# A change to a kernel

A Trainium2 kernel in raw Bass. Each change is traced through the code before it is run; then its result is given, and at the end why.

## The inputs

From the reference program:

~~~python
kernel_name = 'mk_sandwich_d1_jaxref_r8_f4ca7e'
~~~

The reference program's inputs, by name, type and shape:

~~~text
L0_attn_x: float32 [8, 512, 128]
L0_attn_w_q: float32 [16, 64, 128]
L0_attn_w_k: float32 [16, 64, 128]
L0_attn_w_v: float32 [16, 64, 128]
L0_attn_w_o: float32 [1024, 128]
L0_ffn_wqkv: float32 [2, 128, 1536]
L0_ffn_q_scale: float32 [2, 64]
L0_ffn_k_scale: float32 [2, 64]
L0_ffn_wo: float32 [2, 512, 128]
L0_ffn_ln_g: float32 [2, 128]
L0_ffn_ln_b: float32 [2, 128]
L0_ffn_w1: float32 [2, 128, 682]
L0_ffn_b1: float32 [2, 682]
L0_ffn_w2: float32 [2, 341, 128]
L0_ffn_b2: float32 [2, 128]
~~~

## The kernel

This version passes the check below. Parts that the changes do not touch are left out, as marked.

~~~python
from contextlib import ExitStack
import numpy as np
import concourse.bass as bass
from concourse import mybir
F32 = mybir.dt.float32
F32R = mybir.dt.float32r
F16 = mybir.dt.float16
BF16 = mybir.dt.bfloat16
ALU = mybir.AluOpType
ACT = mybir.ActivationFunctionType
AX = mybir.AxisListType
P = 128
BATCH, T, C = 8, 512, 128
NT = T // P
# ... lines 15 to 17 left out
LH, LD = 8, 64
# ... lines 19 to 80 left out
def batch_at(s, k):
    return [s + k] if 0 <= s + k < BATCH else []
# ... lines 83 to 85 left out
def sandwich(nc, x, w_q, w_k, w_v, w_o, wqkv, q_scale, k_scale, wo, ln_g, ln_b, w1, b1, w2, b2,
             ident_c, causal_c, band_c, rope_cos_c, rope_sin_c, out):
    ctx = ExitStack()
    with ctx:
        def sb(name, shape, dt=F32):
            return ctx.enter_context(nc.sbuf_tensor(name, shape, dt))
# ... lines 92 to 116 left out
        xh = sb("xh", [P, NT, C])
# ... lines 118 to 144 left out
        work = sb("work", [P, 4096])
        sq, rot_b = (work[:, 2 * INNER * n:2 * INNER * (n + 1)] for n in range(2))
        qk = [work[:, 2 * INNER * (2 + n):2 * INNER * (3 + n)] for n in range(2)]
        ssq, ssqc, rnorm = sb("ssq", [P, 2 * LH]), sb("ssqc", [P, 2 * LH]), sb("rnorm", [P, 2 * LH])
        lnt, root0 = sb("lnt", [P, 2 * LH]), sb("root0", [P, 2 * LH])
        newt = [sb(f"newt{n}", [P, 2 * LH]) for n in range(3)]
        xtb = [xt, [sb(f"xtb_{s}", [P, T], F32R) for s in ("hi", "lo")]]
        flat = bigs[:, :, :].rearrange("p a n -> p (a n)")
        qz = flat[:, 0:16 * GAP].rearrange("p (r a c n) -> p r a c n", r=2, a=2, c=LPAIRS)
        kz = flat[:, 16 * GAP:16 * GAP + 8 * KEYS].rearrange("p (a c n) -> p a c n", a=2, c=LPAIRS)
        va = sb("lva", [P, NT, 2, LH, LROW], F16)
        vsh = sb("vsh", [P, NT, 2, LH, LROW], F16)
        lprob = sb("lprob", [P, 3, LPAIRS, P])
        lparts = sb("lparts", [P, 2, 2 * INNER], F16)
        lpt = [sb(f"lpt{n}", [P, 2 * LPAIRS, P], F16) for n in range(3)]
        lneg = sb("lneg", [P, 4, LPAIRS])
        linv = sb("linv", [P, 2, 4])
        osb = ysb[:, :, :, :, :].rearrange("p a j e n -> p a (j e n)")
        ot = [mid[n][:, :].rearrange("p (c t) -> p c t", c=LPAIRS) for n in range(2)]
        hs = sb("hs", [P, 3, NT, C])
        cstats, cmv, cvare, cneg = sb("cstats", [P, NT, 6]), sb("cmv", [P, NT, 2]), sb("cvare", [P, NT]), sb("cneg", [P, NT])
        croot, cbias = sb("croot", [P, 2, NT]), sb("cbias", [P, 2, NT])
        dstats, dmv, dvare, dneg = sb("dstats", [P, NT, 6]), sb("dmv", [P, NT, 2]), sb("dvare", [P, NT]), sb("dneg", [P, NT])
        droot, dbias = sb("droot", [P, 2, NT]), sb("dbias", [P, 2, NT])
        gel = work[:, 0:1024].rearrange("p (a n) -> p a n", a=2)
        ugl = work[:, SCORES:SCORES + 1024].rearrange("p (a n) -> p a n", a=2)
        ut = [[flat[:, CHUNKS * T * (2 * r + n):CHUNKS * T * (2 * r + n + 1)].rearrange("p (c t) -> p c t", c=CHUNKS) for n in range(2)]
              for r in range(2)]
        phase, held = sem("phase"), sem("held")
        s_qk, s_x0, s_rope = sem("qk_loaded"), sem("x0_loaded"), sem("rope_loaded")
        s_x, s_const, s_weights, s_out = sem("x_loaded"), sem("const_loaded"), sem("weights_loaded"), sem("out_stored")
        s_lw = sem("layer_weights_loaded")
        pre_pe, pre_act, pre_dve, pre_pool = sem("pre_pe"), sem("pre_act"), sem("pre_dve"), sem("pre_pool")
        lay_pe, lay_act, lay_dve = sem("lay_pe"), sem("lay_act"), sem("lay_dve")
        n_step, n_rstd, xh_ready = sem("n_step"), sem("n_rstd"), sem("xh_ready")
        t_ps, t_hi, t_done = sem("turn_ps"), sem("turn_hi"), sem("turn_done")
        z_ps, z_hi, z_lo = sem("z_ps"), sem("z_hi"), sem("z_lo")
        s_ps, s_max, s_exp = sem("scores_ps"), sem("scores_max"), sem("probs_ready")
        p_hi, p_lo = sem("probs_hi"), sem("probs_lo")
        p_turned = [sem(f"probs_turned{n}") for n in range(3)]
        ones_ready = sem("ones_ready")
        y_ps, rinv_ready, y_norm = sem("y_ps"), sem("rinv_ready"), sem("y_norm")
        a_ps, a_sb = sem("a_ps"), sem("a_sb")
        e_step, e_rstd, e_norm = sem("e_step"), sem("e_rstd"), sem("e_norm")
        b_x_hi, b_x_lo = sem("b_x_hi"), sem("b_x_lo")
# ... lines 190 to 202 left out
        c_step, c_root, c_normed = sem("c_step"), sem("c_root"), sem("c_normed")
        ct_ps, ct_hi, ct_lo = sem("ct_ps"), sem("ct_hi"), sem("ct_lo")
        cg_ps, ca_ps, c_gel, c_u = sem("cg_ps"), sem("ca_ps"), sem("c_gel"), sem("c_u")
        cu_hi, cu_lo = sem("cu_hi"), sem("cu_lo")
        co_ps, co_sb, co_back, c_x = sem("co_ps"), sem("co_sb"), sem("co_back"), sem("c_x")
        d_step, d_root, d_normed, d_out = sem("d_step"), sem("d_root"), sem("d_normed"), sem("d_out")
# ... lines 209 to 231 left out
        def _(sp):
# ... lines 233 to 289 left out
            def c_place_rows(l, b):
                i, first = l * BATCH + b, slice(NT * b, NT * b + NT)
                sp.wait_ge(five_done, FIVE[("back", i)] + 1)
                if i >= 3:
                    sp.wait_ge(c_normed, NT * (i - 2))
                rows, loaded = hs[:, i % 3, :, :], c_rows[i % 3]
# ... lines 296 to 321 left out
        def _(pool):
# ... lines 323 to 327 left out
            def a_root(step, at, m, v, r, root, n):
                pool.wait_ge(step, at)
                pool.tensor_scalar(v[:, :], m[:, :, 1], EPS, None, ALU.add).then_inc(root, 1)
# ... lines 331 to 333 left out
            def a_normed(src, dst, m, r, done):
                for j in range(NT):
                    pool.tensor_scalar(dst(j), src(j), m[:, j, 0:1], r[:, j:j + 1],
                                       ALU.subtract, ALU.mult).then_inc(done, 1)
            def a_first_norm(b):
                a_root(n_step, 2 * NT * (b + 1), mv0, vare0, rstd0, n_rstd, b + 1)
                a_normed(lambda j: x1[:, NT * b + j, :], lambda j: xh[:, j, :], mv0, rstd0, xh_ready)
            a_first_norm(0)
            for g in range(SLOTS):
# ... lines 343 to 352 left out
                if s == 7 and b >= 1:
# ... lines 354 to 357 left out
                    pool.tensor_tensor(x1[:, here, :], x1[:, here, :], xn[:, :, :], ALU.add).then_inc(e_norm, 1)
# ... lines 359 to 377 left out
            def b_add(g):
                pool.wait_ge(b_squared, g + 1)
                squares = sq.rearrange("p (h d) -> p h d", d=LD)
                pool.tensor_tensor(squares[:, :, 0:LD // 2], squares[:, :, 0:LD // 2], squares[:, :, LD // 2:],
                                   ALU.add).then_inc(b_added, 1)
# ... lines 383 to 387 left out
            def b_rotate(g):
                pool.wait_ge(b_turned_a, g + 1)
                pool.wait_ge(b_turned_b, 2 * g + 2)
                pool.tensor_tensor(qk[g % 2], qk[g % 2], rot_b, ALU.add).then_inc(b_rotated, 1)
            def b_refine(g):
                pool.wait_ge(b_root0, g + 1)
                pool.tensor_tensor(newt[0][:, :], root0[:, :], root0[:, :], ALU.mult).then_inc(b_newton, 1)
                pool.wait_ge(b_newton, 4 * g + 1)
                pool.tensor_tensor(newt[1][:, :], newt[0][:, :], ssqc[:, :], ALU.mult).then_inc(b_newton, 1)
                pool.wait_ge(b_newton, 4 * g + 2)
                pool.tensor_scalar(newt[2][:, :], newt[1][:, :], -0.5, 1.5, ALU.mult, ALU.add).then_inc(b_newton, 1)
# ... lines 399 to 401 left out
                pool.tensor_tensor(rnorm[:, :], root0[:, :], newt[2][:, :], ALU.mult).then_inc(b_newton, 1)
            def b_scale(g):
# ... lines 404 to 406 left out
                pool.tensor_tensor(v, v, rnorm[:, :, None].to_broadcast([P, 2 * LH, LD]), ALU.mult).then_inc(b_scaled, 1)
            def c_copy(l, b):
                i = l * BATCH + b
                pool.wait_ge(five_done, FIVE[("back", i)] + 1)
                if i >= 3:
                    pool.wait_ge(c_normed, NT * (i - 2))
                pool.tensor_copy(hs[:, i % 3, :, 0:C // 2], xf[:, NT * b:NT * b + NT, 0:C // 2]).then_inc(c_copied, 1)
            def inverse_root(done, n, m, v, neg, r, bias):
                pool.tensor_scalar(v[:, :], m[:, :, 1], EPS, None, ALU.add).then_inc(done, 1)
                pool.tensor_scalar(neg[:, :], m[:, :, 0], -1.0, None, ALU.mult).then_inc(done, 1)
                pool.wait_ge(done, 4 * n + 2)
                pool.tensor_tensor(r, v[:, :], mhalf[:, 0:NT], ALU.pow).then_inc(done, 1)
                pool.wait_ge(done, 4 * n + 3)
                pool.tensor_tensor(bias, neg[:, :], r, ALU.mult).then_inc(done, 1)
            def c_inverse_root(l, b):
                i = l * BATCH + b
                pool.wait_ge(c_step, 2 * NT * (i + 1))
                if i >= 2:
                    pool.wait_ge(c_normed, NT * (i - 1))
                if i:
                    pool.wait_ge(c_root, 4 * i)
                inverse_root(c_root, i, cmv, cvare, cneg, croot[:, i % 2, :], cbias[:, i % 2, :])
            def d_inverse_root(b):
                pool.wait_ge(d_step, 2 * NT * (b + 1))
                if b >= 2:
                    pool.wait_ge(d_normed, NT * (b - 1))
                if b:
                    pool.wait_ge(d_root, 4 * b)
                inverse_root(d_root, b, dmv, dvare, dneg, droot[:, b % 2, :], dbias[:, b % 2, :])
            def c_low(l, b, n):
                i, rows = l * BATCH + b, HC[n][1]
                m = CHUNKS * i + n
                pool.wait_ge(cu_hi, m + 1)
                pool.tensor_tensor(ut[i % 2][1][0:rows, n, :], ugl[0:rows, m % 2, :],
                                   ut[i % 2][0][0:rows, n, :].bitcast(F32), ALU.subtract).then_inc(cu_lo, 1)
            barrier(pool, 3)
            for l in range(DEPTH):
                if l:
                    pool.wait_ge(co_ps, BATCH * l)
                    zero_keys()
                for s in LSLOTS:
                    for t in tile_at(s, 2):
                        b_rotate(l * TILES + t)
                        b_clamp(l * TILES + t)
                    for t in tile_at(s, 0):
                        b_low(l, t, 0)
                    for t in tile_at(s, 2):
                        b_refine(l * TILES + t)
                        b_scale(l * TILES + t)
                    for t in tile_at(s, 0):
                        b_low(l, t, 1)
                    for t in tile_at(s, 3):
                        b_add(l * TILES + t)
# ... lines 460 to 485 stand in the diff
                return act.activation(dst, src, ACT.Copy)
            act.wait_ge(s_qk, 48)
            copy(ident16[:, :], ident[:, :]).then_inc(pre_act, 1)
            act.wait_ge(s_const, 32)
            act.wait_ge(s_weights, 32)
            copy(causal[:, :], raw_causal).then_inc(pre_act, 1)
            copy(band[:, :, :, :], raw_band.rearrange("p (a n) -> p a n", a=2)[:, :, None, :].to_broadcast([P, 2, LPAIRS, P])).then_inc(pre_act, 1)
            copy(wog[0][:, :, :], raw_o).then_inc(pre_act, 1)
            for n in range(4):
                act.wait_ge(pre_pe, n + 1)
                act.activation(mh[0][:, 4 * n:4 * n + 4, :].rearrange("p h c -> p (h c)"), bank[n][:, :],
                               ACT.Copy, scale=DK ** -0.5).then_inc(pre_act, 1)
            for n in range(2):
                act.wait_ge(pre_pe, n + 5)
                copy(wv[0][:, 512 * n:512 * n + 512], bank[4 + n][:, :]).then_inc(pre_act, 1)
            barrier(act, 1)
            def a_exp(g, j):
                n = NT * g + j
# ... lines 504 to 506 left out
                act.activation(prob[g % 2][:, SO[j]:SO[j] + SW[j]], bank[n % 3][:, 0:SW[j]], ACT.Exp,
                               bias=negmax[:, g % 2, j:j + 1]).then_inc(s_exp, 1)
# ... lines 509 to 554 left out
            def b_soft(l, t, e):
# ... lines 556 to 559 left out
                for c in range(LPAIRS):
                    act.activation(lprob[:, u % 3, c, :], bank[u % 4][:, P * c:P * c + P], ACT.Exp,
                                   bias=lneg[:, u % 4, c:c + 1]).then_inc(b_exp, 1)
# ... lines 563 to 574 left out
            def b_root(g):
# ... lines 576 to 580 left out
                act.activation(root0[:, :], lnt[:, :], ACT.Exp, scale=-0.5).then_inc(b_root0, 1)
# ... lines 582 to 603 left out
                    copy(va[:, n % NT, 0, :, 0:LD], bank[5][:, :].rearrange("p (h n) -> p h n", h=LH)).then_inc(five_hi, 1)
                elif kind == "ot":
                    j = n % NT
                    copy(ot[0][:, :, P * j:P * j + P], bank[5][:, :].rearrange("p (c n) -> p c n", c=LPAIRS)).then_inc(five_hi, 1)
                else:
                    copy(tail[:, :], bank[5][:, :]).then_inc(five_done, 1)
            def attention_weights(l, n):
                if l:
                    act.wait_ge(five_ps, FIVE[("v", TILES * l - 1)] + 1)
                    act.wait_ge(wide_ps, WIDE[("qk", TILES * l - 1)] + 1)
                    act.wait_ge(five_ps, FIVE[("o", BATCH * l - 1)] + 1)
                if n < 3:
                    copy(wl[0][:, INNER * n:INNER * n + INNER], raw_qkv[:, INNER * n:INNER * n + INNER]).then_inc(lay_act, 1)
                else:
                    copy(wol[0][:, :, :], raw_wo).then_inc(lay_act, 1)
            def feed_weights(l):
                if l:
                    act.wait_ge(ca_ps, CHUNKS * BATCH * l)
                    act.wait_ge(co_ps, BATCH * l)
# ... lines 623 to 636 stand in the diff
                copy(xtb[i % 2][0][:, :], wide[:, T:]).then_inc(ct_hi, 1)
            def c_gelu(l, b, n):
                i, rows = l * BATCH + b, HC[n][1]
                m = CHUNKS * i + n
                act.wait_ge(cg_ps, m + 1)
                act.activation(gel[0:rows, m % 2, :], bank[2 * (m % 2)][0:rows, :], ACT.Gelu,
                               bias=b1f[0:rows, 3 + n:4 + n]).then_inc(c_gel, 1)
            def c_high(l, b, n):
# ... lines 645 to 650 stand in the diff
                act.wait_ge(co_ps, i + 1)
                if i:
                    act.wait_ge(co_back, i)
                act.activation(tail[:, :], bank[4][:, :], ACT.Identity, bias=b2c[:, l:l + 1]).then_inc(co_sb, 1)
            def d_norm(b):
                act.wait_ge(d_root, 4 * (b + 1))
                for j in range(NT):
                    t = xf[:, NT * b + j, :]
                    act.activation(t, t, ACT.Identity, bias=dbias[:, b % 2, j:j + 1],
                                   scale=droot[:, b % 2, j:j + 1]).then_inc(d_normed, 1)
            act.wait_ge(s_lw, 16 * 21)
            for n in range(ATTENTION_COPIES):
                attention_weights(0, n)
            feed_weights(0)
            act.preload_act_table_set("natural_log_exp_and_others")
            barrier(act, 3)
            for l in range(DEPTH):
                if l:
                    act.preload_act_table_set("natural_log_exp_and_others")
                for s in LSLOTS:
# ... lines 671 to 675 left out
                        b_root(l * TILES + t)
                    for t in tile_at(s, 0):
                        b_soft(l, t, 1)
                    for t in tile_at(s, 4, 0):
                        b_five(("x", l * BATCH + t // NT))
                    for t in tile_at(s, 0):
                        b_high(l, t, 1)
                    for t in tile_at(s, 3):
                        b_square(l * TILES + t)
                    for t in tile_at(s, -1):
                        b_five(("ot", l * TILES + t))
                    for t in tile_at(s, 2):
                        b_queries(l * TILES + t)
                        b_keys(l * TILES + t)
                    for t in tile_at(s, 1):
                        b_soft(l, t, 0)
                    for t in tile_at(s, -1, NT - 1):
                        b_five(("o", l * BATCH + t // NT))
                    if l and s == 0:
# ... lines 695 to 739 stand in the diff
            dve.wait_ge(pre_act, 4)
            dve.tensor_tensor(wog[1][:, :, :], raw_o, wog[0][:, :, :].bitcast(F32), ALU.subtract).then_inc(pre_dve, 1)
            for n in range(4):
                dve.wait_ge(pre_act, n + 5)
                dve.scalar_tensor_tensor(mh[1][:, 4 * n:4 * n + 4, :].rearrange("p h c -> p (h c)"), bank[n][:, :],
                                         DK ** -0.5, mh[0][:, 4 * n:4 * n + 4, :].rearrange("p h c -> p (h c)").bitcast(F32),
                                         ALU.mult, ALU.subtract).then_inc(pre_dve, 1)
            for n in range(2):
                dve.wait_ge(pre_act, n + 9)
                dve.tensor_tensor(wv[1][:, 512 * n:512 * n + 512], bank[4 + n][:, :],
                                  wv[0][:, 512 * n:512 * n + 512].bitcast(F32), ALU.subtract).then_inc(pre_dve, 1)
            dve.wait_ge(s_x0, 16)
            barrier(dve, 1)
            def low(dst, full, high):
                return dve.tensor_tensor(dst, full, high.bitcast(F32) if high.dtype == F32R else high, ALU.subtract)
            def a_max(g, j):
                n = NT * g + j
                dve.wait_ge(s_ps, n + 1)
                dve.tensor_reduce(negmax[:, g % 2, j:j + 1], bank[n % 3][:, 0:SW[j]], AX.X, ALU.max,
# ... lines 759 to 762 left out
            def a_norm(p):
# ... lines 764 to 767 left out
                dve.tensor_tensor(ysb[:, p % 2, :, :, :].rearrange("p j e n -> p e j n"), y[:, :, :, 0:DK],
                                  rinv[:, :, :, None].to_broadcast([P, 2, NT, DK]), ALU.mult).then_inc(y_norm, 1)
# ... lines 770 to 788 left out
            def a_aggregate(step, n, stat, m):
                dve.wait_ge(step, n)
                for j in range(NT):
                    dve.bn_aggr(m[:, j, :], stat[:, j, :]).then_inc(step, 1)
# ... lines 793 to 843 left out
            def b_rot_a(g):
# ... lines 845 to 847 left out
                dve.tensor_tensor(ra[g % 2], src, table(g, 0, 0, LD), ALU.mult).then_inc(b_turned_a, 1)
            def b_rot_b(g):
# ... lines 850 to 852 left out
                dve.tensor_tensor(rb[:, :, :, 0:half], src[:, :, :, half:LD], table(g, 1, 0, half),
                                  ALU.mult).then_inc(b_turned_b, 1)
                dve.tensor_tensor(rb[:, :, :, half:LD], src[:, :, :, 0:half], table(g, 1, half, LD),
                                  ALU.mult).then_inc(b_turned_b, 1)
            def b_sum(g):
# ... lines 858 to 861 left out
                dve.tensor_reduce(ssq[:, :], squares[:, :, 0:LD // 2], AX.X, ALU.add).then_inc(b_summed, 1)
# ... lines 863 to 876 left out
            def b_normed(l, t, e):
# ... lines 878 to 885 left out
                dve.tensor_tensor(osb[:, g % 2, :].rearrange("p (c e n) -> p c e n", c=LPAIRS, e=2)[:, :, e, :],
                                  y[:, :, 0:LD], linv[:, e, :, None].to_broadcast([P, LPAIRS, LD]), ALU.mult).then_inc(b_norm, 1)
            def b_five(use):
                kind, n = use
                if kind == "back":
                    dve.wait_ge(five_ps, FIVE[use] + 1)
                    here = slice(NT * (n % BATCH), NT * (n % BATCH) + NT)
                    dve.tensor_tensor(xf[:, here, :], bank[5][:, :].rearrange("p (j c) -> p j c", j=NT),
                                      xf[:, here, :], ALU.add).then_inc(five_done, 1)
# ... lines 895 to 908 left out
            def attention_table(l, n):
# ... lines 910 to 912 left out
                dve.tensor_tensor(ropes[:, f, j, :, :], rope[:, f, j, :, :], qks[:, f, :, :], ALU.mult).then_inc(lay_dve, 1)
# ... lines 914 to 920 left out
            def feed_weights(l):
# ... lines 922 to 924 left out
                dve.scalar_tensor_tensor(w1l[1][:, :], raw_w1, cols_raw[:, 0:1], w1l[0][:, :].bitcast(F32),
                                         ALU.mult, ALU.subtract).then_inc(lay_dve, 1)
# ... lines 927 to 931 left out
                for c0, r in ((0, P), (2, HC[2][1])):
                    w = 2 if c0 == 0 else 1
                    dve.tensor_tensor(b1f[0:r, :].rearrange("p (a c) -> p a c", a=2)[:, :, c0:c0 + w],
                                      bank[4][0:r, 0:6].rearrange("p (a c) -> p a c", a=2)[:, :, c0:c0 + w],
                                      cols_raw[0:r, 3:9].rearrange("p (a c) -> p a c", a=2)[:, :, c0:c0 + w],
                                      ALU.add).then_inc(lay_dve, 1)
            def column_ahead(n):
                for t in xtb[n]:
                    dve.memset(t[DK:P, 0:1].bitcast(F32), 0.0).then_inc(pre_dve, 1)
            def c_stats(l, b):
                i = l * BATCH + b
                dve.wait_ge(c_copied, i + 1)
                dve.wait_ge(c_rows[i % 3], 32 * (i // 3 + 1))
                if i:
                    dve.wait_ge(c_step, 2 * NT * i)
                for j in range(NT):
                    dve.bn_stats(cstats[:, j, :], hs[:, i % 3, j, :]).then_inc(c_step, 1)
                dve.wait_ge(c_step, 2 * NT * i + NT)
                if i:
# ... lines 951 to 956 stand in the diff
                low(xtb[i % 2][1][:, :], wide[:, T:], xtb[i % 2][0][:, :]).then_inc(ct_lo, 1)
            def c_gate(l, b, n):
                i, rows = l * BATCH + b, HC[n][1]
                m = CHUNKS * i + n
                dve.wait_ge(c_gel, m + 1)
                dve.wait_ge(ca_ps, m + 1)
                if m >= 2:
                    dve.wait_ge(cu_lo, m - 1)
                dve.scalar_tensor_tensor(ugl[0:rows, m % 2, :], bank[2 * (m % 2) + 1][0:rows, :], b1f[0:rows, n:n + 1],
                                         gel[0:rows, m % 2, :], ALU.add, ALU.mult).then_inc(c_u, 1)
            def c_add(l, b):
                i, here = l * BATCH + b, slice(NT * b, NT * b + NT)
                dve.wait_ge(co_back, i + 1)
                dve.tensor_tensor(xf[:, here, :], wide[:, 0:T].rearrange("p (j c) -> p j c", j=NT),
                                  xf[:, here, :], ALU.add).then_inc(c_x, 1)
            def d_stats(b):
                dve.wait_ge(c_x, (DEPTH - 1) * BATCH + b + 1)
                if b:
                    dve.wait_ge(d_step, 2 * NT * b)
                for j in range(NT):
                    dve.bn_stats(dstats[:, j, :], xf[:, NT * b + j, :]).then_inc(d_step, 1)
                dve.wait_ge(d_step, 2 * NT * b + NT)
                if b:
                    dve.wait_ge(d_root, 4 * b)
                for j in range(NT):
                    dve.bn_aggr(dmv[:, j, :], dstats[:, j, :]).then_inc(d_step, 1)
            def d_add(b):
                here = slice(NT * b, NT * b + NT)
                dve.wait_ge(d_normed, NT * (b + 1))
                dve.tensor_tensor(x1[:, here, :], x1[:, here, :], xf[:, here, :], ALU.add).then_inc(d_out, 1)
            dve.memset(hs[0:1, :, 0:1, C // 2:], 0.0).then_inc(pre_dve, 1)
            dve.wait_ge(s_rope, 32)
            dve.wait_ge(s_lw, 16 * 21)
            for n in range(2 * NT):
                attention_table(0, n)
            for n in range(ATTENTION_COPIES):
                attention_weights(0, n)
            feed_weights(0)
            for n in range(2):
                column_ahead(n)
            barrier(dve, 3)
            for l in range(DEPTH):
                if l:
                    dve.wait_ge(cu_lo, CHUNKS * BATCH * l)
                    dve.wait_ge(ca_ps, CHUNKS * BATCH * l)
                    for n in range(2):
                        column_ahead(n)
                    dve.wait_ge(lay_dve, LAYER_STEPS * l + ATTENTION_STEPS)
# ... lines 1005 to 1013 left out
                        b_rot_a(l * TILES + t)
                    for t in tile_at(s, -1):
                        b_normed(l, t, 1)
                    for t in tile_at(s, -2, NT - 1):
                        b_five(("back", l * BATCH + t // NT))
                    for t in tile_at(s, 4, 0):
                        b_five(("x", l * BATCH + t // NT))
                    for t in tile_at(s, 1):
                        b_neg(l, t, 0)
                        b_neg(l, t, 1)
                    for t in tile_at(s, -1):
                        b_five(("ot", l * TILES + t))
                    for t in tile_at(s, 2):
                        b_queries(l * TILES + t)
                        b_keys(l * TILES + t)
                    if l and s == 0:
                        feed_weights(l)
                for s in CSLOTS:
                    if l + 1 < DEPTH:
# ... lines 1033 to 1045 stand in the diff
                            dve.wait_ge(s_lw, (l + 2) * 16 * 21)
                        if 0 <= s < NT:
                            attention_table(l + 1, 2 * s)
                            attention_table(l + 1, 2 * s + 1)
# ... lines 1050 to 1070 stand in the diff
            for n in range(4):
                for k in range(4):
                    h = 4 * n + k
                    mm = pe.matmul(bank[n][:, P * k:P * k + P], raw_q[:, h, :], raw_k[:, h, :], start=True, stop=True)
                mm.then_inc(pre_pe, 1)
            pe.wait_ge(s_weights, 32)
            for n in range(2):
                for k in range(4):
                    mm = pe.transpose(bank[4 + n][:, P * k:P * k + P], raw_v[:, 4 * n + k, :], ident[:, :])
                mm.then_inc(pre_pe, 1)
            barrier(pe, 1)
            def a_z(g):
                if g:
                    pe.wait_ge(z_lo, g)
                if g % H == 0:
                    pe.wait_ge(t_done, TURN[("x", g // H)] + 1)
                three(pe, bank[5][:, :], cut(mh, lambda t: t[:, g % H, :]),
                      cut(xta[g // H % 2], lambda t: t[:, :])).then_inc(z_ps, 1)
            def a_scores(g, j):
# ... lines 1090 to 1113 left out
            def a_turned(use):
# ... lines 1115 to 1128 left out
                else:
                    for j in range(NT):
                        src = {"y": lambda: ysb[:, use[1] % 2, j, :, :].rearrange("p e n -> p (e n)"),
                               "x": lambda: xh[:, j, :],
# ... lines 1133 to 1280 left out
            def c_turn(l, b):
                i = l * BATCH + b
                pe.wait_ge(c_normed, NT * (i + 1))
                if b == 0:
                    pe.wait_ge(b_qk_lo, 2 * TILES * (l + 1))
                if i:
                    pe.wait_ge(ct_lo, i)
                for j in range(NT):
                    mm = pe.transpose(wide[:, T + P * j:T + P * j + P], xh[:, j, :], ident[:, :])
                mm.then_inc(ct_ps, 1)
            def c_in(l, b, n):
                i, (r0, rows) = l * BATCH + b, HC[n]
                m = CHUNKS * i + n
                if n == 0:
                    pe.wait_ge(ct_lo, i + 1)
                if b == n == 0:
                    pe.wait_ge(b_exp, 2 * LPAIRS * TILES * (l + 1))
                    pe.wait_ge(lay_dve, LAYER_STEPS * (l + 1))
                if m >= 2:
                    pe.wait_ge(c_u, m - 1)
                for gate, done in ((1, cg_ps), (0, ca_ps)):
                    acc = bank[2 * (m % 2) + 1 - gate][0:rows, :]
                    three(pe, acc, cut(w1l, lambda t: t[:, HID * gate + r0:HID * gate + r0 + rows]),
                          cut(xtb[i % 2], lambda t: t[:, :])).then_inc(done, 1)
            def c_out(l, b):
                i = l * BATCH + b
                if b == 0:
                    pe.wait_ge(b_norm, 2 * TILES * (l + 1))
                if i:
                    pe.wait_ge(co_sb, i)
                for n in range(CHUNKS):
                    rows = HC[n][1]
                    pe.wait_ge(cu_lo, CHUNKS * i + n + 1)
                    mm = three(pe, bank[4][:, :], cut(w2l, lambda t: t[0:rows, n, :]),
                               cut(ut[i % 2], lambda t: t[0:rows, n, :]), start=n == 0, stop=n == CHUNKS - 1)
                mm.then_inc(co_ps, 1)
            def c_back(l, b):
                i = l * BATCH + b
                pe.wait_ge(co_sb, i + 1)
                if i:
                    pe.wait_ge(c_x, i)
                for j in range(NT):
                    mm = pe.transpose(wide[:, P * j:P * j + P], tail[:, P * j:P * j + P], ident[:, :])
                mm.then_inc(co_back, 1)
            feed_bias(0)
            barrier(pe, 3)
            for l in range(DEPTH):
                for s in LSLOTS:
                    if l and s == -1:
                        feed_bias(l)
                    for t in tile_at(s, 1):
                        b_turn(l, t)
                    for t in tile_at(s, -2, NT - 1):
                        b_five(("o", l * BATCH + t // NT))
                    for t in tile_at(s, -1):
                        b_pv(l, t, 0)
                    for t in tile_at(s, 1):
                        b_five(("v", l * TILES + t))
                    for t in tile_at(s, 3):
                        b_qk(l, t)
                    for t in tile_at(s, -1):
                        b_pv(l, t, 1)
                    for t in tile_at(s, 4, 0):
                        b_five(("x", l * BATCH + t // NT))
                    for t in tile_at(s, -2, NT - 1):
                        b_five(("back", l * BATCH + t // NT))
                    for t in tile_at(s, 1):
                        b_scores(l, t)
                    for t in tile_at(s, -1):
# ... lines 1350 to 1370 stand in the diff
                            c_out(l, b)
# ... lines 1372 to 1377 stand in the diff
    t = np.arange(T, dtype=f)
    freqs = t[:, None] * (f(1.0) / f(10000.0) ** (half / f(LD)))[None, :]
    power = (t - T // 2) / f(WINDOW // 2)
    scale = ((half + f(0.4 * LD)) / f(1.4 * LD))[None, :] ** power[:, None]
    both = lambda a: np.concatenate([a, a], axis=-1)
    cos, sin, scale = both(np.cos(freqs)), both(np.sin(freqs)), both(scale)
    sin[:, :LD // 2] *= -1
    return [np.stack([a * scale * f(8.0), a / scale], axis=1).astype(f) for a in (cos, sin)]
def constants():
    i, r = np.arange(P)[:, None], np.arange(P)[None, :]
    causal = np.where(np.arange(P)[None, :] > i, MASKED, 0.0).astype(np.float32)
    inside = (r >= i % LD) & (r <= i % LD + WINDOW)
    band = [np.where(a, 0.0, MASKED).astype(np.float32) for a in (inside & ((i >= LD) | (r >= LD)), inside)]
    cos, sin = rope_tables()
    return {"ident": np.eye(P, dtype=np.float32), "causal": causal, "band": np.concatenate(band, axis=1),
            "rope_cos": cos, "rope_sin": sin}
_INS = ["L0_attn_x", "L0_attn_w_q", "L0_attn_w_k", "L0_attn_w_v", "L0_attn_w_o", "L0_ffn_wqkv", "L0_ffn_q_scale",
        "L0_ffn_k_scale", "L0_ffn_wo", "L0_ffn_ln_g", "L0_ffn_ln_b", "L0_ffn_w1", "L0_ffn_b1", "L0_ffn_w2", "L0_ffn_b2"]
# ... lines 1396 to 1409 left out
~~~

## The check

Each version is built for the chip and then run in the instruction-level simulator with its race detector on. The run must end, and the outputs must be finite and agree with the reference within bounds. A version can fail by a data race, a semaphore race, a deadlock, NaN or inf, wrong values, a read of memory that it has not written, or a refusal by the build. The simulator fills memory that was never written with NaN and refuses most reads of bytes that still belong to an earlier tile.

## Change 1, to the kernel above

~~~diff
--- before.py
+++ after.py
@@ -460,26 +460,26 @@
                 for s in CSLOTS:
                     if l + 1 < DEPTH:
                         for b in batch_at(s, -1):
+                            c_low(l, b, 1)
                             c_low(l, b, 2)
+                        for b in batch_at(s, 4):
+                            c_copy(l, b)
                         for b in batch_at(s, 0):
                             c_low(l, b, 0)
-                            c_low(l, b, 1)
-                        for b in batch_at(s, 4):
-                            c_copy(l, b)
                         for b in batch_at(s, 3):
                             c_inverse_root(l, b)
                     else:
-                        for b in batch_at(s, -1):
+                        for b in batch_at(s, 1):
+                            c_inverse_root(l, b)
+                        for b in batch_at(s, -2):
                             c_low(l, b, 1)
                             c_low(l, b, 2)
-                        for b in batch_at(s, -3):
-                            d_inverse_root(b)
+                        for b in batch_at(s, -1):
+                            c_low(l, b, 0)
                         for b in batch_at(s, 4):
                             c_copy(l, b)
-                        for b in batch_at(s, 3):
-                            c_inverse_root(l, b)
-                        for b in batch_at(s, 0):
-                            c_low(l, b, 0)
+                        for b in batch_at(s, -4):
+                            d_inverse_root(b)
         @block.scalar
         def _(act):
             def copy(dst, src):
@@ -623,14 +623,6 @@
                 act.activation(w1l[0][:, :], raw_w1, ACT.Identity, scale=cols_raw[:, 0:1]).then_inc(lay_act, 1)
                 copy(w2l[0][:, 0:2, :], raw_w2[:, 0:2, :]).then_inc(lay_act, 1)
                 copy(w2l[0][0:HC[2][1], 2, :], raw_w2[0:HC[2][1], 2, :]).then_inc(lay_act, 1)
-            def c_norm(l, b):
-                i = l * BATCH + b
-                act.wait_ge(c_root, 4 * (i + 1))
-                if i:
-                    act.wait_ge(ct_ps, i)
-                for j in range(NT):
-                    act.activation(xh[:, j, :], hs[:, i % 3, j, :], ACT.Identity, bias=cbias[:, i % 2, j:j + 1],
-                                   scale=croot[:, i % 2, j:j + 1]).then_inc(c_normed, 1)
             def c_xt(l, b):
                 i = l * BATCH + b
                 act.wait_ge(ct_ps, i + 1)
@@ -645,6 +637,8 @@
                 i, rows = l * BATCH + b, HC[n][1]
                 m = CHUNKS * i + n
                 act.wait_ge(c_u, m + 1)
+                if i >= 2 and n == 0:
+                    act.wait_ge(co_ps, i - 1)
                 copy(ut[i % 2][0][0:rows, n, :], ugl[0:rows, m % 2, :]).then_inc(cu_hi, 1)
             def c_tail(l, b):
                 i = l * BATCH + b
@@ -695,45 +689,40 @@
                         feed_weights(l)
                 for s in CSLOTS:
                     if l + 1 < DEPTH:
-                        for b in batch_at(s, 1):
-                            c_xt(l, b)
                         for b in batch_at(s, 0):
                             c_gelu(l, b, 0)
-                        for b in batch_at(s, -1):
-                            c_high(l, b, 2)
-                        for b in batch_at(s, 0):
+                            c_high(l, b, 0)
                             c_gelu(l, b, 1)
-                            c_high(l, b, 0)
-                        for b in batch_at(s, 2):
-                            c_norm(l, b)
+                        for b in batch_at(s, -2):
+                            c_tail(l, b)
                         for b in batch_at(s, 0):
                             c_gelu(l, b, 2)
                             c_high(l, b, 1)
-                        for b in batch_at(s, -1):
-                            c_tail(l, b)
+                        for b in batch_at(s, 2):
+                            c_xt(l, b)
+                        for b in batch_at(s, 0):
+                            c_high(l, b, 2)
                         if s == 0:
                             act.wait_ge(s_lw, (l + 2) * 16 * 21)
                         if 0 <= s < ATTENTION_COPIES:
                             attention_weights(l + 1, s)
                     else:
-                        for b in batch_at(s, 2):
-                            c_norm(l, b)
+                        for b in batch_at(s, 1):
+                            c_xt(l, b)
                         for b in batch_at(s, -1):
                             c_high(l, b, 2)
                         for b in batch_at(s, 0):
                             c_gelu(l, b, 0)
-                        for b in batch_at(s, -2):
+                        for b in batch_at(s, -4):
+                            d_norm(b)
+                        for b in batch_at(s, 0):
+                            c_high(l, b, 0)
+                            c_gelu(l, b, 1)
+                        for b in batch_at(s, -1):
                             c_tail(l, b)
                         for b in batch_at(s, 0):
-                            c_gelu(l, b, 1)
-                        for b in batch_at(s, 1):
-                            c_xt(l, b)
-                        for b in batch_at(s, 0):
-                            c_high(l, b, 0)
+                            c_gelu(l, b, 2)
                             c_high(l, b, 1)
-                            c_gelu(l, b, 2)
-                        for b in batch_at(s, -4):
-                            d_norm(b)
         @block.vector
         def _(dve):
             dve.wait_ge(s_weights, 32)
@@ -951,6 +940,14 @@
                     dve.wait_ge(c_root, 4 * i)
                 for j in range(NT):
                     dve.bn_aggr(cmv[:, j, :], cstats[:, j, :]).then_inc(c_step, 1)
+            def c_norm(l, b):
+                i = l * BATCH + b
+                dve.wait_ge(c_root, 4 * (i + 1))
+                if i:
+                    dve.wait_ge(ct_ps, i)
+                for j in range(NT):
+                    dve.tensor_scalar(xh[:, j, :], hs[:, i % 3, j, :], croot[:, i % 2, j:j + 1], cbias[:, i % 2, j:j + 1],
+                                      ALU.mult, ALU.add).then_inc(c_normed, 1)
             def c_xt(l, b):
                 i = l * BATCH + b
                 dve.wait_ge(ct_hi, i + 1)
@@ -1033,13 +1030,15 @@
                         for b in batch_at(s, -1):
                             c_gate(l, b, 2)
                         for b in batch_at(s, 2):
-                            c_stats(l, b)
+                            c_norm(l, b)
                         for b in batch_at(s, 0):
                             c_gate(l, b, 0)
+                        for b in batch_at(s, 1):
+                            c_xt(l, b)
                         for b in batch_at(s, -3):
                             c_add(l, b)
-                        for b in batch_at(s, 1):
-                            c_xt(l, b)
+                        for b in batch_at(s, 3):
+                            c_stats(l, b)
                         for b in batch_at(s, 0):
                             c_gate(l, b, 1)
                         if s == 0:
@@ -1050,21 +1049,22 @@
                         if 1 <= s <= ATTENTION_COPIES:
                             attention_weights(l + 1, s - 1)
                     else:
+                        for b in batch_at(s, 0):
+                            c_gate(l, b, 0)
+                        for b in batch_at(s, 1):
+                            c_xt(l, b)
+                        for b in batch_at(s, 3):
+                            c_stats(l, b)
+                        for b in batch_at(s, -6):
+                            d_add(b)
+                        for b in batch_at(s, 0):
+                            c_gate(l, b, 1)
+                            c_gate(l, b, 2)
                         for b in batch_at(s, -1):
-                            c_gate(l, b, 2)
-                        for b in batch_at(s, -3):
+                            c_add(l, b)
                             d_stats(b)
                         for b in batch_at(s, 3):
-                            c_stats(l, b)
-                        for b in batch_at(s, 0):
-                            c_gate(l, b, 0)
-                            c_gate(l, b, 1)
-                        for b in batch_at(s, 1):
-                            c_xt(l, b)
-                        for b in batch_at(s, -5):
-                            d_add(b)
-                        for b in batch_at(s, -2):
-                            c_add(l, b)
+                            c_norm(l, b)
         @block.tensor
         def _(pe):
             pe.wait_ge(s_qk, 48)
@@ -1350,21 +1350,6 @@
                         b_five(("ot", l * TILES + t))
                 for s in CSLOTS:
                     if l + 1 < DEPTH:
-                        for b in batch_at(s, 1):
-                            c_turn(l, b)
-                        for b in batch_at(s, 0):
-                            c_in(l, b, 0)
-                            c_in(l, b, 1)
-                            c_in(l, b, 2)
-                        for b in batch_at(s, -2):
-                            c_back(l, b)
-                        for b in batch_at(s, -1):
-                            c_out(l, b)
-                    else:
-                        for b in batch_at(s, -3):
-                            c_back(l, b)
-                        for b in batch_at(s, 1):
-                            c_turn(l, b)
                         for b in batch_at(s, 0):
                             c_in(l, b, 0)
                         for b in batch_at(s, -2):
@@ -1372,6 +1357,22 @@
                         for b in batch_at(s, 0):
                             c_in(l, b, 1)
                             c_in(l, b, 2)
+                        for b in batch_at(s, -2):
+                            c_back(l, b)
+                        for b in batch_at(s, 2):
+                            c_turn(l, b)
+                    else:
+                        for b in batch_at(s, 1):
+                            c_turn(l, b)
+                        for b in batch_at(s, 0):
+                            c_in(l, b, 0)
+                            c_in(l, b, 1)
+                        for b in batch_at(s, -1):
+                            c_out(l, b)
+                        for b in batch_at(s, 0):
+                            c_in(l, b, 2)
+                        for b in batch_at(s, -1):
+                            c_back(l, b)
 def rope_tables():
     f = np.float32
     half = np.arange(0, LD, 2, dtype=f)
~~~

### Trace

1. Hunks in diff order.
 - Pool, non-last layers: `c_low` n=1 moves from offset 0 to -1, and `c_copy` (4) now sits before `c_low` n=0. Touches `ut`, `ugl`, `hs`, `cu_lo`, `c_copied`.
 - Pool, last layer: `c_inverse_root` 3→1, `c_low` n=1,2 -1→-2, n=0 0→-1, `d_inverse_root` -3→-4 and last. Touches `c_root`, `cu_lo`, `d_root`.
 - Scalar: `c_norm` is removed; it held waits on `c_root` and `ct_ps`.
 - Scalar `c_high` gains a wait on `co_ps`, `i - 1`.
 - Scalar slot order changes in both branches: `c_tail`, `c_xt`, `c_gelu`, `c_high`, `d_norm`.
 - Vector: `c_norm` is added as `tensor_scalar` hs→xh, scalars `croot`, `cbias`, with the same two waits.
 - Vector slot order, both branches: `c_norm` 2 or 3, `c_stats` 3, last-layer `d_stats` -3→-1, `c_add` -2→-1, `d_add` -5→-6.
 - Tensor order: non-last layers have `c_out` at -2 and `c_turn` at 2, last; last layer has `c_out` and `c_back` at -1.

2. The moved norm. Its operands are SBUF fp32 tiles and two `[P,1]` scalars of one dtype, which the Trainium skill (VectorE, Scalar operands) permits. `croot*x + cbias` is the same affine as before. Who writes the bytes? Pool writes `croot` and `cbias`; `dve.wait_ge(c_root, 4 * (i + 1))` covers all four increments. `hs` comes from the copy, the DMA and, for half of row 0 in tile 0, a memset ahead of `barrier(dve, 3)`; the copy and the DMA are both waited for in the earlier `c_stats` on the same queue. The overwrite of `xh` is held by `ct_ps, i`. Pool's reuse of `croot[:, i % 2, :]` waits for `c_normed, NT * (i - 1)`. The engine change leaves no unordered access here.

3. Reuse of `ut[i % 2]`. With `c_out` later, could `c_high(i, 0)` overwrite what `c_out(i-2)` reads? The added `act.wait_ge(co_ps, i - 1)` requires outputs 0..i-2. For i=2 the value is 1, i.e. output 0. Chunks 1 and 2 follow on the scalar queue, and Pool's low half follows through `cu_hi`. Ordered.

4. Reuse of `xtb` in non-last layers. In slot s, scalar `c_xt(s+2)` writes `xtb[s%2]` while `c_in(s)` reads it. The scalar waits for `ct_ps` of `c_turn(s+2)`, placed on the tensor queue after `c_in(s, 2)`. The skill's TensorE page says matmuls complete in program order, so the reads are over. The low half follows `ct_hi`. Closed.

5. Progress in non-last layers, middle slot s. Vector begins with gate(s-1,2), whose gelu is in scalar slot s-1. `c_norm(s+2)` needs root(s+2), Pool slot s-1, and turn(s+1), PE slot s-1. Gate(s,0) needs `cu_lo` from low(s-1,1), early in Pool slot s. Scalar high(s,2) needs gate(s,2), which is first in vector slot s+1; vector slot s needs nothing later from scalar. PE out(s-2) needs low(s-2,2), Pool slot s-1. Tail(s-2) and back(s-2) meet in slot s, and back also needs add(s-3), vector slot s. No cycle appears.

6. Last layer, start of the norm pipeline. Vector slot s has stats(s+3) and norm(s+3), while Pool's root(s+3) is in Pool slot s+2. Does that close a cycle? Pool must first finish slot s+1: root(s+2), low(s-1,1), low(s-1,2), low(s,0), copy(s+5), d_root(s-3). Low(s,0) needs gate(s,0), the first item of vector slot s, which is already issued. Copy(s+5) needs norms through s+2, vector slot s-1. Root(s+3) stands first in Pool slot s+2, so it is reachable. For batch 0: vector slot -3 waits for root(0) in Pool slot -1, with only copies 1 and 2 before it. Copy(3), which needs norm(0), comes after root(0). It works, with Pool about two slots ahead.

7. Last layer, gates. Gate(s,0) needs low(s-1,1), Pool slot s+1, behind root(s+2), whose stats are in vector slot s-1. Gate(s,2) needs low(s,0), also in Pool slot s+1. Out(s-1) needs low(s-1,2) there too. All are reachable before the end of vector slot s.

8. Last layer, `d_stats`. The new place is offset -1, so d_stats(b) runs in vector slot b+1. Inside it:
 `if b: dve.wait_ge(d_root, 4 * b)`
 requires Pool's d_inverse_root(0..b-1). Pool places d_inverse_root(b-1) at offset -4, slot b+3, after that slot's `c_low` calls.
 For b=0, slot 1: no wait on `d_root`.
 For b=1, slot 2: wait for `d_root` >= 4, all four increments of d_inverse_root(0), placed in Pool slot 4.
 What must Pool pass first? Slot 3: root(4), low(1,1), low(1,2), low(2,0), copy(7). Low(2,0) needs gate(2,0), already issued in vector slot 2. Slot 4: root(5), whose stats(5) are earlier in vector slot 2; low(2,1) and low(2,2), whose gates are also earlier in vector slot 2; then low(3,0).

9. Low(3,0) executes `pool.wait_ge(cu_hi, m + 1)` with m = CHUNKS*i, i = l*8+3. That increment comes from scalar high(3,0), which waits for `c_u, m + 1` from gate(3,0). Gate(3,0) is the first item of vector slot 3. Vector is held in slot 2 at d_stats(1), before reaching slot 3.
 The ring is: vector d_stats(1) → Pool d_inverse_root(0) → Pool low(3,0) → scalar high(3,0) → vector gate(3,0) → vector d_stats(1).

10. Could another increment break the ring? `d_root` rises only inside `inverse_root(d_root, ...)`, called for batch 0 only in Pool slot 4. `c_u` rises only in gates. The old offsets put d_stats(b) in slot b+3 and d_inverse_root(b-1) in Pool slot b+2, so the printed dependence was reachable. The new one is two slots too late. No timing changes this.

11. Remaining place: d_add at -6 needs slot 13 for batch 7. The range `CSLOTS` stands in left-out lines, so nothing is concluded. The ring in slot 2 comes earlier anyway.

12. The ring in steps 8 and 9 is certain on every schedule in the last layer. No earlier unordered access was found, and values never reach the output comparison. The forecast is that vector, Pool and scalar stop, followed by tensor, and the run does not end.

Verdict before the run: it deadlocks (chance of passing: 3 in 100).

### Result

The version deadlocked.

~~~text
DeadlockException: Deadlock detected!
simulate(): machine quiescent with 26 timeline(s) still parked — deadlock:
  core 0 I-1219: parked on SemWait { wait: SyncWait { sync_type: semaphore, id: 202, ant_name: Some("d_out"), wait_mode: sem_ge_imm, wait_value: Some(1), wait_reg: None }, receive_overhead_ns: 0 }
  core 0 I-13411: parked on SemWait { wait: SyncWait { sync_type: semaphore, id: 200, ant_name: Some("d_root"), wait_mode: sem_ge_imm, wait_value: Some(4), wait_reg: None }, receive_overhead_ns: 7 }
  core 0 I-31867: parked on SemWait { wait: SyncWait { sync_type: semaphore, id: 192, ant_name: Some("c_u"), wait_mode: sem_ge_imm, wait_value: Some(34), wait_reg: None }, receive_overhead_ns: 29 }
[cut]
~~~

## Trying a fix

Steps 8 and 9 found it: `d_root` at 4 is `d_stats(1)`, and `c_u` at 34 is the tensor queue's `c_in` for batch 3, chunk 2, which waits for `gate(3,0)` as scalar `c_high` for batch 3, chunk 0 does. One offset later suffices: `gate(3,0)` then precedes `d_stats(1)`, and Pool's placement and the early `c_add` both stay.

~~~diff
--- before.py
+++ after.py
@@ -1063,4 +1063,5 @@
                         for b in batch_at(s, -1):
                             c_add(l, b)
+                        for b in batch_at(s, -2):
                             d_stats(b)
                         for b in batch_at(s, 3):
~~~

`d_stats(b)` now runs in vector slot b+2, while `d_inverse_root(b-1)` ends Pool slot b+3. Pool's `c_low` before it needs gates only through (b+2, 0), and its `c_copy` of b+7 needs the norm of b+4 from vector slot b+1, so the ring opens. The waits on `d_step` and `d_root` stay. The main risk is `d_add` at -6: batch 7 needs slot 13, and the range `CSLOTS` is left out. It is likely wide enough. Chance of passing: 76 in 100.

The patched version passed the check.

The run confirms that the ring is open and that values agree in the simulator; the patched version was not run on a chip. The patch cures the fault and adds no wait. It gives up one slot of the earlier `d_stats` placement and keeps `d_inverse_root` at -4 and `c_add` at -1. The forecast guessed that the left-out `CSLOTS` was wide enough. Matching outputs need the `d_add` of batch 7 in slot 13, which bears the guess out.

## Why change 1 failed

The deciding rule is in the code: each queue stops at an unmet wait, so nothing placed behind that wait can supply it. Before the change the feeder of the `d_root` wait stood one slot ahead of `d_stats`, in Pool slot b+2 against vector slot b+3. On a chip. the same ring would hang too; the Trainium skill's page on debugging hangs names unsatisfiable semaphore waits as a cause.

The trace in hindsight. The forecast before the run was right, and steps 8 and 9 decided it. One side count is false, in step 6: "with only copies 1 and 2 before it". `batch_at(s, 4)` also puts copy(0) in slot -4, ahead of root(0), so three copies precede it; that copy needs only earlier work and the step's conclusion stands. Step 10's "two slots too late" is the distance from `d_stats`, not the size of the repair: moving `d_stats` one slot was enough. Step 11 rested on the left-out `CSLOTS` and rightly concluded nothing. The failing run settled that the machine reaches the last layer, batch 3, before it stops. The passing run of the patched version also settles that the later `d_add` is reached and that the values agree.

To carry over. When a software-pipelined stage moves earlier on one queue, or a stage that feeds one of its waits moves later on another queue, look up the slot of that feeder, and check that everything queued ahead of that feeder can finish without work behind the wait.
